# Per-group signalling of the edge-sum matmuls from TensorE to the VectorE accumulation (`add_edges`, `add_sums`, `s_sum`)

A Trainium2 kernel in raw Bass, reviewed for correctness before it was run.

## The reference

~~~python
import numpy as np
import jax
import jax.numpy as jnp
def _softmax(x, axis=-1):
    return jax.nn.softmax(x, axis=axis)
def _gelu(x):
    return jax.nn.gelu(x, approximate=True)
def _silu(x):
    return jax.nn.silu(x)
def _sigmoid(x):
    return jax.nn.sigmoid(x)
def _layernorm(x, axis=-1, eps=1e-05):
    m = jnp.mean(x, axis=axis, keepdims=True)
    v = jnp.var(x, axis=axis, keepdims=True)
    return (x - m) / jnp.sqrt(v + eps)
def _scatter_add(tgt, idx, src, axis=0):
    return tgt.at[idx].add(src)
def _segment_sum(src, seg, n):
    return jax.ops.segment_sum(src, seg, n)
kernel_name = 'mk_gnn_resnorm_d1_gnn_r8_da2d11'
def setup_inputs(seed: int=0):
    np.random.seed(seed)
    _w = jnp.asarray
    def _rec_inputs():
        import jax
        import jax.numpy as jnp
        _gk = jax.random.key(seed)
        x = -0.000202 + 1 * jax.random.normal(jax.random.fold_in(_gk, 1), (6250, 128), jnp.float32)
        src = jax.random.randint(jax.random.fold_in(_gk, 2), (100000,), 0, 6250, jnp.int32)
        dst = jnp.minimum((6250 * jax.random.uniform(jax.random.fold_in(_gk, 3), (100000,)) ** 2.0).astype(jnp.int32), 49999)
        _o = jnp.argsort(dst, stable=True)
        src = src[_o]
        dst = dst[_o]
        return (x, src, dst)
    x, src, dst = _rec_inputs()
    def _L0_gnn_setup():
        import jax, jax.numpy as jnp
        import numpy as np
        N_NODES, N_EDGES = (6250, 100000)
        NODE_D, MSG_D, OUT_D = (128, 128, 128)
        def _linear_params(key, d_in, d_out):
            kw, _ = jax.random.split(key)
            W = jax.random.normal(kw, (d_in, d_out), jnp.float32) * np.float32(1.0 / np.sqrt(d_in))
            b = jnp.zeros((d_out,), jnp.float32)
            return (W, b)
        key = jax.random.key(seed)
        ks = jax.random.split(key, 12)
        node_features = jax.random.normal(ks[0], (N_NODES, NODE_D), jnp.float32)
        src = jax.random.randint(ks[1], (N_EDGES,), 0, N_NODES, dtype=jnp.int32)
        dst = jax.random.randint(ks[2], (N_EDGES,), 0, N_NODES, dtype=jnp.int32)
        W_msg_1, b_msg_1 = _linear_params(ks[3], NODE_D, MSG_D)
        W_msg_2, b_msg_2 = _linear_params(ks[4], MSG_D, MSG_D)
        W_msg_3, b_msg_3 = _linear_params(ks[5], MSG_D, MSG_D)
        W_att_1, b_att_1 = _linear_params(ks[6], 2 * NODE_D, 1)
        W_att_2, b_att_2 = _linear_params(ks[7], 2 * NODE_D, 1)
        W_att_3, b_att_3 = _linear_params(ks[8], 2 * NODE_D, 1)
        W_c1, b_c1 = _linear_params(ks[9], MSG_D + NODE_D, OUT_D)
        W_c2, b_c2 = _linear_params(ks[10], OUT_D, OUT_D)
        return {'node_features': node_features, 'src': src, 'dst': dst, 'W_msg_1': W_msg_1, 'b_msg_1': b_msg_1, 'W_msg_2': W_msg_2, 'b_msg_2': b_msg_2, 'W_msg_3': W_msg_3, 'b_msg_3': b_msg_3, 'W_att_1': W_att_1, 'b_att_1': b_att_1, 'W_att_2': W_att_2, 'b_att_2': b_att_2, 'W_att_3': W_att_3, 'b_att_3': b_att_3, 'W_c1': W_c1, 'b_c1': b_c1, 'W_c2': W_c2, 'b_c2': b_c2}
    _L0_gnn_all = _L0_gnn_setup()
    _L0_gnn_in = {k: v for k, v in _L0_gnn_all.items() if k in ('W_msg_1', 'b_msg_1', 'W_msg_2', 'b_msg_2', 'W_msg_3', 'b_msg_3', 'W_att_1', 'b_att_1', 'W_att_2', 'b_att_2', 'W_att_3', 'b_att_3', 'W_c1', 'b_c1', 'W_c2', 'b_c2')}
    del _L0_gnn_all
    return {'x': x, 'src': src, 'dst': dst, 'L0_gnn_W_msg_1': _L0_gnn_in['W_msg_1'], 'L0_gnn_b_msg_1': _L0_gnn_in['b_msg_1'], 'L0_gnn_W_msg_2': _L0_gnn_in['W_msg_2'], 'L0_gnn_b_msg_2': _L0_gnn_in['b_msg_2'], 'L0_gnn_W_msg_3': _L0_gnn_in['W_msg_3'], 'L0_gnn_b_msg_3': _L0_gnn_in['b_msg_3'], 'L0_gnn_W_att_1': _L0_gnn_in['W_att_1'], 'L0_gnn_b_att_1': _L0_gnn_in['b_att_1'], 'L0_gnn_W_att_2': _L0_gnn_in['W_att_2'], 'L0_gnn_b_att_2': _L0_gnn_in['b_att_2'], 'L0_gnn_W_att_3': _L0_gnn_in['W_att_3'], 'L0_gnn_b_att_3': _L0_gnn_in['b_att_3'], 'L0_gnn_W_c1': _L0_gnn_in['W_c1'], 'L0_gnn_b_c1': _L0_gnn_in['b_c1'], 'L0_gnn_W_c2': _L0_gnn_in['W_c2'], 'L0_gnn_b_c2': _L0_gnn_in['b_c2']}
def reference(x, src, dst, L0_gnn_W_msg_1, L0_gnn_b_msg_1, L0_gnn_W_msg_2, L0_gnn_b_msg_2, L0_gnn_W_msg_3, L0_gnn_b_msg_3, L0_gnn_W_att_1, L0_gnn_b_att_1, L0_gnn_W_att_2, L0_gnn_b_att_2, L0_gnn_W_att_3, L0_gnn_b_att_3, L0_gnn_W_c1, L0_gnn_b_c1, L0_gnn_W_c2, L0_gnn_b_c2):
    import jax
    import jax.numpy as jnp
    def _L0_gnn_ref(node_features, src, dst, W_msg_1, b_msg_1, W_msg_2, b_msg_2, W_msg_3, b_msg_3, W_att_1, b_att_1, W_att_2, b_att_2, W_att_3, b_att_3, W_c1, b_c1, W_c2, b_c2):
        import jax, jax.numpy as jnp
        import numpy as np
        N_NODES, N_EDGES = (6250, 100000)
        NODE_D, MSG_D, OUT_D = (128, 128, 128)
        def _linear_params(key, d_in, d_out):
            kw, _ = jax.random.split(key)
            W = jax.random.normal(kw, (d_in, d_out), jnp.float32) * np.float32(1.0 / np.sqrt(d_in))
            b = jnp.zeros((d_out,), jnp.float32)
            return (W, b)
        h = node_features
        N = h.shape[0]
        hs = h[src]
        hd = h[dst]
        e = jnp.concatenate([hs, hd], axis=1)
        a1 = jnp.exp(jax.nn.relu(e @ W_att_1 + b_att_1))
        a2 = jnp.exp(jax.nn.relu(e @ W_att_2 + b_att_2))
        a3 = jnp.exp(jax.nn.relu(e @ W_att_3 + b_att_3))
        att1 = jax.ops.segment_sum(a1, dst, num_segments=N)
        att2 = jax.ops.segment_sum(a2, dst, num_segments=N)
        att3 = jax.ops.segment_sum(a3, dst, num_segments=N)
        avg_a = (a1 / att1[dst] + a2 / att2[dst] + a3 / att3[dst]) / 3.0
        m = avg_a * jax.nn.relu(jax.nn.relu(jax.nn.relu(hs @ W_msg_1 + b_msg_1) @ W_msg_2 + b_msg_2) @ W_msg_3 + b_msg_3)
        deg = jax.ops.segment_sum(jnp.ones((src.shape[0], 1), h.dtype), dst, num_segments=N)
        h_neigh = jax.ops.segment_sum(m, dst, num_segments=N) / jnp.maximum(deg, 1.0)
        hc = jnp.concatenate([h, h_neigh], axis=1)
        out = jax.nn.relu(hc @ W_c1 + b_c1) @ W_c2 + b_c2
        return out
    x = _layernorm(x + _L0_gnn_ref(x, src, dst, L0_gnn_W_msg_1, L0_gnn_b_msg_1, L0_gnn_W_msg_2, L0_gnn_b_msg_2, L0_gnn_W_msg_3, L0_gnn_b_msg_3, L0_gnn_W_att_1, L0_gnn_b_att_1, L0_gnn_W_att_2, L0_gnn_b_att_2, L0_gnn_W_att_3, L0_gnn_b_att_3, L0_gnn_W_c1, L0_gnn_b_c1, L0_gnn_W_c2, L0_gnn_b_c2), axis=-1)
    return x
_drawn_inputs = setup_inputs
def setup_inputs(seed=0):
    import zlib
    import numpy as np
    out = dict(_drawn_inputs(seed))
    spreads = {'L0_gnn_b_msg_1': (0.0, 0.8),
     'L0_gnn_b_msg_2': (0.0, 2.0),
     'L0_gnn_b_msg_3': (0.0, 2.0),
     'L0_gnn_b_c1': (0.0, 0.395),
     'L0_gnn_b_c2': (0.0, 0.305)}
    factors = {'L0_gnn_W_msg_1': 8.0,
     'L0_gnn_W_msg_2': 7.931,
     'L0_gnn_W_msg_3': 4.98,
     'L0_gnn_W_att_1': 8.0,
     'L0_gnn_W_att_2': 8.0,
     'L0_gnn_W_att_3': 8.0}
    for name, (base, spread) in spreads.items():
        noise = np.random.default_rng([zlib.crc32(name.encode()), seed]).standard_normal(out[name].shape)
        drawn = base * np.exp(spread * noise) if base else spread * noise
        out[name] = jnp.asarray(drawn.astype(out[name].dtype))
    for name, factor in factors.items():
        out[name] = (out[name] * factor).astype(out[name].dtype)
    return out
~~~

## The kernel before

This version passed the check below.

Parts that the change does not touch are left out, as marked.

~~~python
import itertools
import math
import numpy as np
import concourse.bass as bass
import concourse.mybir as mybir
from contextlib import ExitStack
P = 128
HEADS = 3
WIN = 48
TILES = 2
GROUP = TILES * P
ROW = P + HEADS
CHUNK = 4
COLS = CHUNK * P
UNIT = 8
DONE = float(1 << 20)
FAR = 64.0
BEYOND = 4096.0
PARTS = 3 * HEADS
CELL = 32
SUMS_AT = 64
FLT_MAX = 3.4028234663852886e38
EPS = 1e-5
DOWN = 2.0 ** 64
HOT = 3
HOT_GROUPS = 94
HOT_WIDTHS = (6, 9, 10)
PAIRS = 4
RING = 8
TWO, THREE = 2, 3
AHEAD = 3
NEAR = 6
HOTS = 4
Q_RING = 6
REGS = 16
# ... lines 36 to 52 left out
def gnn_program(nc, x, x_t, src, dst, w_first, w_rest, b_rows, table, hot_table, near_table, q_table, out, n_edges):
    f32, bf16, i32 = mybir.dt.float32, mybir.dt.bfloat16, mybir.dt.int32
    ALU, ACT, AX = mybir.AluOpType, mybir.ActivationFunctionType, mybir.AxisListType.X
# ... lines 56 to 78 left out
    COUNT_STEPS = -(-n_hot // PAIRS)
    HOT_AT = COUNT_STEPS + 2
    LONG = COUNT_STEPS
# ... lines 82 to 97 left out
    with ctx:
        def sb(name, shape, dt=f32):
            return ctx.enter_context(nc.sbuf_tensor(name, shape, dt))
        def sem(name):
            return ctx.enter_context(nc.semaphore(name))
# ... lines 103 to 137 left out
        FIN = max(6 * COLS, THREE * n_hot_w)
# ... lines 139 to 151 left out
        HOT_RING = PAIRS * TILES
# ... lines 153 to 186 left out
        WORK = 7536
# ... lines 188 to 200 left out
        bank = [ctx.enter_context(nc.psum_tensor(f"bank{i}", [P, 512], f32)) for i in range(8)]
# ... lines 202 to 204 left out
        T_RING = 5
# ... lines 206 to 217 left out
        COUNT_PIECES = 20
# ... lines 219 to 244 left out
        SPLIT_STEPS = 5
# ... lines 246 to 258 left out
        DIST_STEPS = 4
# ... lines 260 to 494 left out
        BLOCKS = 4
        hot_block, at = area(at, BLOCKS, 1 + ROW)
        assert at <= WORK
        LOGITS_BANK, SUM_BANKS, MASK_BANK, EXP_BANK, SIDE_BANKS = 1, (0, 2), 3, 4, (5, 6, 7)
        assert HOT * P <= HEADS * P and (HEADS + 1) * P <= 512
        LEFT_STEPS, LEFT_PE, LEFT_END = (0, 15, 16, 17), 18, 19
        assert LEFT_END < HOT_AT - 4 and LEFT_PE * PAIRS < n_hot
        COUNT_BANKS = SIDE_BANKS + (EXP_BANK,)
        FOUR = len(COUNT_BANKS)
        LEFT_FREE = (LEFT_PE + 1) * PAIRS - FOUR + 1
        LEFT_NEXT = (LEFT_PE + 1) * PAIRS
        LEFT_BANK = COUNT_BANKS[LEFT_NEXT % FOUR]
        hot_end = HOT_AT + n_blocks + 2
        HOT_ADDED = 3
        INDEX_STEPS = 5 + len(range(0, n_hot, CELL))
# ... lines 510 to 519 left out
        FINAL_EVERY, FINAL_STEPS = (4, 3), 8
        LAST, LAST_FROM = len(finals) - 1, 2
        A, B, C = LAST - 3, LAST - 2, LAST - 1
# ... lines 523 to 527 left out
        U = len(first_order)
# ... lines 529 to 542 left out
        LATE_AT = U - 20
# ... lines 544 to 603 left out
        s_ha = sem("s_ha")
        s_sum = sem("s_sum")
        s_acc = sem("s_acc")
        s_fxl = sem("s_fxl")
# ... lines 608 to 633 left out
        ADDED = HEADS - 1
# ... lines 635 to 667 left out
        def final_pe(pe, c, step, summed):
            b, nb = finals[c]
            at = first_slot(c)
            FIRST_BANK, SECOND_BANK, THIRD_BANK = final_banks(c)
# ... lines 672 to 715 left out
        FINAL_Y, FINAL_FIT = 3, 5
        def final_act(act, c, step):
            nb, two, at = finals[c][1], c % 2, first_slot(c)
            mine = slice(at, at + nb)
            FIRST_BANK, SECOND_BANK, THIRD_BANK = final_banks(c)
# ... lines 721 to 752 left out
        def final_dve(dve, c, step):
            nb, two, at = finals[c][1], c % 2, first_slot(c)
            mine = slice(at, at + nb)
            FIRST_BANK, SECOND_BANK, THIRD_BANK = final_banks(c)
# ... lines 757 to 771 left out
            elif step in (2, 3) and step - 1 <= len(halves(c)):
# ... lines 773 to 775 left out
                dve.wait_ge(of(s_fs, c), 3 * (rank(c) + 1))
                done = scaled_to(c, half) - ADDED * len(blocks)
                for k in range(1, HEADS):
                    if k >= 2:
                        dve.wait_ge(of(s_fv, c), done + (k - 1) * len(blocks))
                    for i in blocks:
                        dve.scalar_tensor_tensor(v_fin[:, at + i, :],
# ... lines 783 to 808 left out
            elif step == 6:
                dve.wait_ge(of(s_fd, c), 2 * (rank(c) + 1))
                near, fit, done = spread[:, two, mine], refine[:, mine], FINAL_FIT * rank(c)
                dve.tensor_tensor(fit, near, near, ALU.mult).then_inc(of(s_fi, c), 1)
                dve.wait_ge(of(s_fi, c), done + 1)
                dve.scalar_tensor_tensor(fit, moments[:, two, mine, 1], EPS, fit, ALU.add,
                                         ALU.mult).then_inc(of(s_fi, c), 1)
                dve.wait_ge(of(s_fi, c), done + 2)
                dve.tensor_scalar(fit, fit, -0.5, 1.5, ALU.mult, ALU.add).then_inc(of(s_fi, c), 1)
                dve.wait_ge(of(s_fi, c), done + 3)
                dve.tensor_tensor(near, near, fit, ALU.mult).then_inc(of(s_fi, c), 1)
                dve.wait_ge(of(s_fi, c), done + 4)
                dve.scalar_tensor_tensor(shift[:, two, mine], moments[:, two, mine, 0], -1.0, near, ALU.mult,
                                         ALU.mult).then_inc(of(s_fi, c), 1)
# ... lines 823 to 853 left out
        def edge_pass(first):
            order = first_order if first else again_order
            n_units = len(order)
            places = [2 if first and i < LONG else 1 for i in range(n_units)]
            place = [sum(places[:i]) for i in range(n_units)]
            def taken(i, ring):
                return sum(at < place[i] + places[i] - ring for at in place) - 1
            def uses(i, ring):
                return sum(place[n] % ring == place[i] % ring for n in range(i + 1))
            def groups_to(i):
                return sum(len(u) for u in order[:i + 1])
            def n_tiles(i):
                return len(order[i]) * TILES
            def width(i):
                return width_of(order[i][0])
            n_long = sum(n > 1 for n in places)
            assert all(n > 1 for n in places[:n_long])
# ... lines 871 to 875 left out
            def hot_of(i):
                at = place[i] % HOTS * COLS
                return hot[0:WIN, at:at + len(order[i]) * GROUP]
            def mask_of(i):
                return mask[:, i % THREE, 0:n_tiles(i) * width(i)].rearrange("p (t w) -> p t w", t=n_tiles(i))
# ... lines 881 to 890 left out
            def near_of(i):
                at = place[i] % NEAR * COLS
                return near[:, at:at + len(order[i]) * GROUP]
            def near_landed(eng, i):
                eng.wait_ge(s_near[place[i] % NEAR], 16 * uses(i, NEAR))
            def q_landed(eng, i):
                eng.wait_ge(s_qw[i % Q_RING], 16 * sum(len(order[n]) for n in range(i % Q_RING, i + 1, Q_RING)))
            def final_steps(i):
                if not first:
# ... lines 900 to 934 left out
            with Straight(nc) if first else nc.Block() as block:
                @block.gpsimd
                def _(pool):
                    if first:
                        for j in range(THREE):
                            pool.wait_ge(s_tab[j], 16 * len(range(j, n_chunks, THREE)))
                        pool.wait_ge(s_src, 16)
                    for n, u in enumerate(order):
                        if taken(n, RING) >= 0:
                            pool.wait_ge(s_sum, groups_to(taken(n, RING)))
                        for j, g in enumerate(u):
                            for h in range(TILES):
# ... lines 947 to 954 left out
                def _(sp):
                    def load_near(i):
                        n = len(order[i]) * GROUP
                        if taken(i, NEAR) >= 0:
                            near_used(sp, taken(i, NEAR))
                        at = order[i][0] * GROUP
                        sp.dma_start(near_of(i), near_table[at:at + n].partition_broadcast(WIN)).then_inc(
                            s_near[place[i] % NEAR], 16)
                    window = window_registers(sp)
                    def load_q(i):
                        if i >= Q_RING:
                            sp.wait_ge(s_q, i - Q_RING + 1)
                        for j, g in enumerate(order[i]):
                            node = window(g)
                            row = (node % P) * (n_blocks + 1) + node // P
# ... lines 970 to 975 left out
                        if b == 0:
                            sp.wait_ge(s_ones, 1)
                            for j in range(THREE):
                                sp.wait_ge(s_tab[j], 16 * len(range(j, n_chunks, THREE)))
                        sp.dma_start(hot_block[0:m, b % BLOCKS, 1:1 + ROW],
                                     table[b * P:b * P + m, :]).then_inc(s_hb[b % BLOCKS], 16)
                    load, load_late, load_behind, store, stored = final_sp(sp)
                    if not first:
                        store_distances(sp, s_prep, s_nt)
                    sp.wait_ge(s_nt1 if first else s_nt, 16)
                    full = sum(at + n <= NEAR for at, n in zip(place, places))
                    for i in range(full):
                        load_near(i)
                    if first:
                        store_parts(sp)
                    prepared(sp, 1)
                    if first:
                        sp.wait_ge(s_qt, 32)
                    for i in range(Q_RING - 2):
                        load_q(i)
                    HOT_STORES = HOT_AT // 2
                    loaded = full
                    for at in range(-AHEAD, n_steps):
                        while loaded < n_units and taken(loaded, NEAR) <= at + AHEAD:
                            load_near(loaded)
                            loaded += 1
                        if at + AHEAD + Q_RING - 2 < n_units:
                            load_q(at + AHEAD + Q_RING - 2)
                        if first and HOT_STORES <= at < HOT_STORES + HEADS:
                            k = at - HOT_STORES
                            for h in range(HOT):
                                to = (k * HOT + h) * P
                                sp.dma_start(column(hot_table[to:to + P]), per_node[:, h, k:k + 1]).then_inc(s_hl, 16)
                        if first and at == HOT_AT - 4:
                            sp.wait_ge(s_hl, 16 * HEADS * HOT)
                            sp.wait_ge(s_left, len(LEFT_STEPS) + 2)
                            sp.dma_start(hot_ld[:, :, :].rearrange("p k d -> p (k d)"),
                                         hot_table[:].partition_broadcast(P)).then_inc(s_hl, 16)
                        if first and 0 <= at - HOT_AT + 2 < n_blocks:
                            load_block(at - HOT_AT + 2)
                        if first and at == hot_end:
                            sp.wait_ge(s_hm, n_blocks)
                            for c in range(2):
                                load(c)
                            load_late()
                        for c, step in final_steps(at):
                            if step == 5:
                                load_behind(c)
                            if step == FINAL_STEPS - 1:
                                store(c)
                    for i in range(n_units - NEAR, n_units):
                        near_landed(sp, i)
                    for j in range(Q_RING):
                        q_landed(sp, n_units - 1 - (n_units - 1 - j) % Q_RING)
                @block.tensor
                def _(pe):
                    even = bank[SIDE_BANKS[0]]
                    distances_made(pe, 2)
                    for r in range(n_rows):
                        last = pe.transpose(even[0:1, r * P:(r + 1) * P], win_col[:, r:r + 1], ident[:, :])
                    last.then_inc(s_ptr, 1)
                    distances_made(pe, 3)
                    for h in range(TILES):
                        for r in range(n_rows):
                            last = pe.transpose(bank[h][:, r * P:(r + 1) * P],
                                                dist[:, r, h * P:(h + 1) * P], ident[:, :])
                        last.then_inc(s_ptr, 1)
                    prepared(pe, 1 + TILES)
                    def edge_q(i):
                        q_landed(pe, i)
                        one_hot_ready(pe, i)
                        if i >= 1:
                            pe.wait_ge(s_qs, i)
                        for t in range(n_tiles(i)):
                            last = pe.matmul(bank[LOGITS_BANK][:, t * PARTS:(t + 1) * PARTS],
                                             hot_of(i)[:, t * P:(t + 1) * P],
                                             q_win[0:WIN, i % Q_RING, t // TILES * PARTS:(t // TILES + 1) * PARTS],
                                             start=True, stop=True)
                        last.then_inc(s_q, 1)
                    def add_edges(i):
                        sums, rows_here, w = bank[SUM_BANKS[i % TWO]], rows_of(i), width(i)
                        pe.wait_ge(s_wt, i + 1)
                        if i >= TWO:
                            pe.wait_ge(s_acc, groups_to(i - TWO))
                        for j in range(len(order[i])):
                            at = j * (HEADS + 1) * w
                            for h in range(TILES):
                                t = j * TILES + h
                                pe.matmul(sums[:, at:at + HEADS * w], rows_here[:, t, 0:P], wt_of(i)[:, t, :],
                                          start=h == 0, stop=h == TILES - 1)
                            for h in range(TILES):
                                t = j * TILES + h
                                last = pe.matmul(sums[SUMS_AT:SUMS_AT + HEADS + 1, at + HEADS * w:at + HEADS * w + w],
                                                 a_col[:, i % THREE, t, :], mask_of(i)[:, t, :],
                                                 start=h == 0, stop=h == TILES - 1)
                        last.then_inc(s_sum, len(order[i]))
                    def count_edges(step):
                        for g in range(step * PAIRS, min((step + 1) * PAIRS, n_hot)):
                            n = width_of(g) * n_blocks
                            pe.wait_ge(s_lo, g // TWO + 1)
                            if g >= FOUR:
                                pe.wait_ge(s_cadd, g - FOUR + 1)
                            if g == LEFT_NEXT:
                                pe.wait_ge(s_left, len(LEFT_STEPS) + 1)
                            for h in range(TILES):
                                t = g * TILES + h
                                pe.wait_ge(s_oh, t + 1)
                                pe.matmul(bank[COUNT_BANKS[g % FOUR]][:, 0:n], hot_lo[:, t % HOT_RING, :],
                                          hot_comb[:, t % HOT_RING, 0:n], start=h == 0,
                                          stop=h == TILES - 1).then_inc(s_ct, 1)
                    def hot_edges(b):
                        m = block_nodes(b)
                        rows_here = hot_block[0:m, b % BLOCKS, 0:1 + P]
                        if b == 0:
                            pe.wait_ge(s_cadd, n_hot)
                            for h in range(HOT):
                                pe.matmul(bank[SIDE_BANKS[h]][:, 0:HEADS * (P + 1)], zero_col[:, 0:1].to_broadcast([P, P]),
                                          zero_col[:, 0:1].to_broadcast([P, HEADS * (P + 1)]), start=True, stop=False)
                        pe.wait_ge(s_hb[b % BLOCKS], 16 * (b // BLOCKS + 1))
                        pe.wait_ge(s_hw, HEADS * (b + 1))
                        for h in range(HOT):
                            for k in range(HEADS):
                                last = pe.matmul(bank[SIDE_BANKS[h]][:, k * (P + 1):(k + 1) * (P + 1)],
                                                 hot_wt[0:m, b % THREE, k, h * P:(h + 1) * P], rows_here,
                                                 start=False, stop=b == n_blocks - 1 and k == HEADS - 1)
                        last.then_inc(s_hm, 1)
                    def turn_hot():
                        pe.wait_ge(s_hd, 2)
                        for h in range(HOT):
                            pe.wait_ge(s_hc, h + 1)
                            to = bank[SIDE_BANKS[h]]
                            for k in range(HEADS):
                                pe.transpose(to[:, k * P:(k + 1) * P], hot_out[:, h, k, 1:1 + P], ident[:, :])
                            sums = to[SUMS_AT:SUMS_AT + HEADS + 1, HEADS * P:(HEADS + 1) * P]
                            for d in range(most):
                                at = most - d + h * P
                                pe.matmul(sums, tally_rows[0:n_hot, d, :], start_hot[0:n_hot, at:at + P],
                                          start=d == 0, stop=False)
                            pe.matmul(sums[0:HEADS, :], hot_out[:, h, :, 0], ident[:, :], start=False,
                                      stop=True).then_inc(s_hp, 1)
                    edge_q(0)
                    edge_q(1)
                    pe.wait_ge(s_fill, 1)
                    for i in range(n_steps):
                        if i < n_units:
                            add_edges(i)
                        if i + 2 < n_units:
                            edge_q(i + 2)
                        if first and i < COUNT_STEPS:
                            count_edges(i)
                        if i == LEFT_PE:
                            pe.wait_ge(s_left, len(LEFT_STEPS))
                            if first:
                                pe.wait_ge(s_cadd, LEFT_FREE)
                            pe.transpose(bank[LEFT_BANK][0:1, 0:P], least[:, :], ident[:, :]).then_inc(s_least, 1)
                        if first and 0 <= i - HOT_AT - 2 < n_blocks:
                            hot_edges(i - HOT_AT - 2)
                        if first and i == hot_end:
                            turn_hot()
                        for c, step in final_steps(i):
                            final_pe(pe, c, step, groups_to(ready[c]))
                @block.scalar
                def _(act):
                    def hot_logits(b, k):
                        m = block_nodes(b)
                        if b == 0:
                            act.wait_ge(s_hl, 16 * (HEADS * HOT + 1))
                            act.wait_ge(s_cadd, n_hot)
                        act.wait_ge(s_hb[b % BLOCKS], 16 * (b // BLOCKS + 1))
                        n = HEADS * b + k
                        if n >= TWO:
                            act.wait_ge(s_he, n - TWO + 1)
                        act.activation(hot_logit[0:m, n % TWO, :], hot_ld[0:m, k, :], ACT.Relu,
                                       bias=hot_block[0:m, b % BLOCKS, 1 + P + k:2 + P + k]).then_inc(s_hr, 1)
                    def hot_exp(b, k):
                        m, n = block_nodes(b), HEADS * b + k
                        act.wait_ge(s_hr, n + 1)
                        if n >= 1:
                            act.wait_ge(s_hw, n)
                        act.activation(bank[EXP_BANK][0:m, 0:hot_nodes], hot_logit[0:m, n % TWO, :],
                                       ACT.Exp).then_inc(s_he, 1)
                    def one_hot(i):
                        if by_dve(i):
                            return
                        before, n = made_by(i, False), len(order[i]) * GROUP
                        near_landed(act, i)
                        if taken(i, HOTS) >= 0:
                            act.wait_ge(s_q, taken(i, HOTS) + 1)
                        for h in range(-(-n // COLS)):
                            here = slice(h * COLS, min((h + 1) * COLS, n))
                            of = gap[0:WIN, 0:here.stop - here.start]
# ... lines 1167 to 1244 left out
                def _(dve):
# ... lines 1246 to 1319 left out
                        if b >= THREE:
                            dve.wait_ge(s_hm, b - THREE + 1)
                        dve.scalar_tensor_tensor(hot_wt[0:m, b % THREE, k, :], bank[EXP_BANK][0:m, 0:hot_nodes],
                                                 FLT_MAX, counts[0:m, b, :], ALU.min, ALU.mult).then_inc(s_hw, 1)
                    def copy_hot():
                        dve.wait_ge(s_hm, n_blocks)
                        for h in range(HOT):
                            dve.tensor_copy(hot_out[:, h, :, :], bank[SIDE_BANKS[h]][:, 0:HEADS * (P + 1)].rearrange(
                                "p (k f) -> p k f", k=HEADS)).then_inc(s_hc, 1)
                    def add_hot(done):
                        dve.wait_ge(s_acc, done)
                        for h in range(HOT):
                            nodes = slice(h * P, (h + 1) * P)
                            dve.wait_ge(s_hp, h + 1)
                            of = bank[SIDE_BANKS[h]]
                            dve.tensor_tensor(acc[:, 0:HEADS, nodes], acc[:, 0:HEADS, nodes],
                                              of[:, 0:HEADS * P].rearrange("p (k d) -> p k d", k=HEADS),
                                              ALU.add).then_inc(s_ha, 1)
                            dve.tensor_tensor(sums_all[:, nodes], sums_all[:, nodes],
                                              of[SUMS_AT:SUMS_AT + HEADS + 1, HEADS * P:(HEADS + 1) * P],
                                              ALU.add).then_inc(s_ha, 1)
                        dve.wait_ge(s_ha, 2 * HOT)
                    def one_hot(i):
                        if taken(i, HOTS) >= 0:
                            dve.wait_ge(s_q, taken(i, HOTS) + 1)
                        near_landed(dve, i)
                        dve.tensor_scalar(hot_of(i), near_of(i), less_col[0:WIN, 0:1], 0.0, ALU.add, ALU.is_equal).then_inc(s_eq, 1)
                    def left(step):
                        dve.wait_ge(s_left, step)
                        if first and step == 1:
                            tally_done()
                        if step == 0:
                            last = dve.tensor_tensor(hit[:, :, :], dst_left[:, :, :],
                                                     win_col[:, :].unsqueeze(2).to_broadcast([P, n_rows, GROUP]),
                                                     ALU.subtract)
                        elif step == 1:
                            last = dve.tensor_tensor(hit[:, :, :], hit[:, :, :],
                                                     wide[:, :].unsqueeze(2).to_broadcast([P, n_rows, GROUP]),
                                                     ALU.is_lt)
                        elif step == 2:
                            last = dve.scalar_tensor_tensor(dst_left[:, :, :], hit[:, :, :], DONE, dst_left[:, :, :],
                                                            ALU.mult, ALU.add)
                        else:
                            last = dve.tensor_reduce(least[:, :], dst_left[:, :, :].rearrange("p r e -> p (r e)"),
                                                     AX, ALU.min)
                        last.then_inc(s_left, 1)
                    def another_pass():
                        dve.wait_ge(s_least, 1)
                        dve.tensor_reduce(least_all[:, :], bank[LEFT_BANK][0:1, 0:P], AX,
                                          ALU.min).then_inc(s_left, 1)
                        dve.wait_ge(s_left, len(LEFT_STEPS) + 1)
                        if first:
                            dve.scalar_tensor_tensor(more[:, :], least_all[:, :], DONE, late[:, :],
                                                     ALU.is_lt, ALU.max).then_inc(s_left, 1)
                        else:
                            dve.tensor_scalar(more[:, :], least_all[:, :], DONE, None, ALU.is_lt).then_inc(s_left, 1)
                    window = window_registers(dve)
                    def masks(i):
                        u = order[i]
                        if i >= THREE:
                            dve.wait_ge(s_sum, groups_to(i - THREE))
                        n, w = n_tiles(i), width(i)
                        at = dst_t[:, u[0]:u[-1] + 1, :].rearrange("p g h -> p (g h)")
                        dve.tensor_tensor(mask_of(i),
                                          columns[:, 0:w].unsqueeze(1).to_broadcast([P, n, w]),
                                          at.unsqueeze(2).to_broadcast([P, n, w]),
                                          ALU.is_equal).then_inc(s_mask, 1)
                    def logits_of(i):
                        n = n_tiles(i)
                        mine = logit[:, i % TWO, 0:n * HEADS].rearrange("p (t k) -> p t k", k=HEADS)
                        dve.wait_ge(s_q, i + 1)
                        dve.tensor_reduce(mine, bank[LOGITS_BANK][:, 0:n * PARTS].rearrange(
                            "p (t j k) -> p t k j", j=3, k=HEADS), AX, ALU.add).then_inc(s_qs, 1)
                        rows_landed(dve, i)
                        dve.wait_ge(s_qs, i + 1)
                        dve.tensor_tensor(mine, mine, rows_of(i)[:, 0:n, P:ROW], ALU.add).then_inc(s_lg, 1)
                    def weights(i):
                        n, w = n_tiles(i), width(i)
                        dve.wait_ge(s_exp, i + 1)
                        if wt_user(i) >= 0:
                            dve.wait_ge(s_sum, groups_to(wt_user(i)))
                        dve.tensor_scalar(a_col[:, i % THREE, 0:n, 0:HEADS],
                                          expo[:, i % TWO, 0:n * HEADS].rearrange("p (t k) -> p t k", k=HEADS),
                                          1.0, FLT_MAX, ALU.max, ALU.min).then_inc(s_a, 1)
                        dve.wait_ge(s_mcopy, i + 1)
                        dve.wait_ge(s_a, i + 1)
                        dve.tensor_tensor(wt_of(i).rearrange("p t (k w) -> p t k w", w=w),
                                          bank[MASK_BANK][:, 0:n * w].rearrange("p (t w) -> p t w", t=n).unsqueeze(
                                              2).to_broadcast([P, n, HEADS, w]),
                                          a_col[:, i % THREE, 0:n, 0:HEADS].unsqueeze(3).to_broadcast(
                                              [P, n, HEADS, w]), ALU.mult).then_inc(s_wt, 1)
                    def add_sums(i):
                        w = width(i)
                        if first and i == 0:
                            dve.wait_ge(s_zero, zeroed)
                        dve.wait_ge(s_sum, groups_to(i))
                        for j, g in enumerate(order[i]):
                            start = window(g)
                            done = groups_to(i) - len(order[i]) + j
                            if done >= 1:
                                dve.wait_ge(s_acc, done)
                            sums, at = bank[SUM_BANKS[i % TWO]], j * (HEADS + 1) * w
                            here = acc[:, :, bass.ds(start, w)]
                            dve.tensor_tensor(here, here, sums[:, at:at + (HEADS + 1) * w].rearrange(
                                "p (k w) -> p k w", w=w), ALU.add).then_inc(s_acc, 1)
                    masks(0)
                    if n_units > 1:
                        masks(1)
                    logits_of(0)
                    weights(0)
                    for i in range(n_steps):
                        hot_step = first and 0 <= i - HOT_AT - 1 < n_blocks
                        if hot_step:
                            hot_weights(i - HOT_AT - 1, 0)
                        if i + 1 < n_units:
                            logits_of(i + 1)
                        if first and 0 <= i - 1 < COUNT_STEPS:
                            add_counts(i - 1)
                        if first and i < COUNT_STEPS:
                            one_hots(i)
                        if i + 2 < n_units:
                            masks(i + 2)
                        if i + 1 < n_units:
                            weights(i + 1)
                        if hot_step:
                            hot_weights(i - HOT_AT - 1, 1)
                        if i + AHEAD < n_units and by_dve(i + AHEAD):
                            one_hot(i + AHEAD)
                        if hot_step:
                            hot_weights(i - HOT_AT - 1, 2)
                        if i >= 1:
                            add_sums(i - 1)
                        if i == n_units - 1:
                            add_sums(i)
                        if first and i == LATE_AT:
                            late_bias(dve)
                        for c, step in final_steps(i):
                            final_dve(dve, c, step)
                        if first and i == hot_end:
                            copy_hot()
                        if first and i == hot_end + 1:
                            add_hot(groups_to(i - 1))
                        if i in LEFT_STEPS:
                            left(LEFT_STEPS.index(i))
                        if first and i == LEFT_STEPS[0]:
                            tally_hot()
                        if i == LEFT_END:
                            another_pass()
                            if first:
                                dve.memset(hot_block[:, :, 0:1], 1.0).then_inc(s_ones, 1)
        more_reg = nc.alloc_registers("more")
        def more_known(eng):
            eng.wait_ge(s_left, len(LEFT_STEPS) + 2)
        def branch(finish=None):
            nc.regs_load(more_reg, more[0:1, 0:1])
            if finish:
                finish()
            nc.br_cmp(more_reg, 0, on_true="pass_end", on_false="pass_again", comp_op="IS_EQ",
                      engines=mybir.ALL_ENGINES)
        edge_pass(first=True)
        for eng in (nc.tensor, nc.scalar, nc.vector, nc.gpsimd, nc.sync):
            more_known(eng)
        branch(final_sp(nc.sync)[-1])
        with nc.body("pass_again", valid_engines=mybir.ALL_ENGINES):
            nc.all_engine_barrier()
            nc.gpsimd.dma_reset(range(s_first.num, s_last.num + 1))
            nc.all_engine_barrier(sems_to_clear=range(s_first.num, s_last.num + 1))
            edge_pass(first=False)
            with nc.Block() as block:
                @block.tensor
                def _(pe):
                    for c in range(len(finals)):
                        for step in range(FINAL_STEPS):
                            final_pe(pe, c, step, None)
                @block.scalar
                def _(act):
                    for c in range(len(finals)):
                        for step in range(FINAL_STEPS):
                            final_act(act, c, step)
                @block.vector
                def _(dve):
                    late_bias(dve)
                    for c in range(len(finals)):
                        for step in range(FINAL_STEPS):
                            final_dve(dve, c, step)
                @block.sync
                def _(sp):
                    load, load_late, load_behind, store, stored = final_sp(sp)
                    load_late()
                    for c in range(2):
                        load(c)
                    for c in range(len(finals)):
                        load_behind(c)
                        store(c)
                    stored()
            branch()
        nc.switch_bb("pass_end")
_INS = ["x", "src", "dst",
# ... lines 1518 to 1542 left out
def kernel(**inputs):
# ... lines 1544 to 1547 left out
    for name, v in laid_out({name: np.asarray(inputs[name]) for name in _INS}).items():
        arrays[f"in_{name}"] = np.ascontiguousarray(v)
        a[name] = nc.dram_tensor(f"in_{name}", v.shape, mybir.dt.from_np(v.dtype), kind="ExternalInput").ap()
    n, d = inputs["x"].shape
    table = nc.dram_tensor("message_table", (n, ROW), mybir.dt.float32, kind="Internal").ap()
    hot_table = nc.dram_tensor("hot_logits", (HEADS * HOT * P,), mybir.dt.float32, kind="Internal").ap()
    n_near = -(-inputs["src"].shape[0] // (GROUP * P)) * GROUP * P
    near_table = nc.dram_tensor("near_nodes", (n_near,), mybir.dt.bfloat16, kind="Internal").ap()
    q_table = nc.dram_tensor("logit_parts", ((P + WIN) * (-(-n // P) + 1), PARTS), mybir.dt.bfloat16, kind="Internal").ap()
    out = nc.dram_tensor("out", (n, d), mybir.dt.float32, kind="ExternalOutput").ap()
# ... lines 1558 to 1562 left out
~~~

## The change

Each unit of edge groups is summed by matmuls into one PSUM bank, and VectorE then adds each group's columns into its window of `acc`. This version raises `s_sum` by one after each group instead of by the whole unit's count after the unit. `add_sums` waits for exactly the group it is about to add, so VectorE can add the first group while TensorE still works on the next. The semaphore's total per unit stays the same, so the other waits on `groups_to(...)` keep their meaning.

~~~diff
--- before.py
+++ after.py
@@ -1067,9 +1067,9 @@
                                 t = j * TILES + h
                                 last = pe.matmul(sums[SUMS_AT:SUMS_AT + HEADS + 1, at + HEADS * w:at + HEADS * w + w],
                                                  a_col[:, i % THREE, t, :], mask_of(i)[:, t, :],
                                                  start=h == 0, stop=h == TILES - 1)
-                        last.then_inc(s_sum, len(order[i]))
+                            last.then_inc(s_sum, 1)
                     def count_edges(step):
                         for g in range(step * PAIRS, min((step + 1) * PAIRS, n_hot)):
                             n = width_of(g) * n_blocks
                             pe.wait_ge(s_lo, g // TWO + 1)
@@ -1411,12 +1411,12 @@
                     def add_sums(i):
                         w = width(i)
                         if first and i == 0:
                             dve.wait_ge(s_zero, zeroed)
-                        dve.wait_ge(s_sum, groups_to(i))
                         for j, g in enumerate(order[i]):
                             start = window(g)
                             done = groups_to(i) - len(order[i]) + j
+                            dve.wait_ge(s_sum, done + 1)
                             if done >= 1:
                                 dve.wait_ge(s_acc, done)
                             sums, at = bank[SUM_BANKS[i % TWO]], j * (HEADS + 1) * w
                             here = acc[:, :, bass.ds(start, w)]
~~~

## The check

The check is the build for the chip, then a run in the instruction-level simulator with its race detector on. The run must end, and the outputs must be finite and agree with the reference within bounds. The ways it can end:

A. it passes
B. a data race: two accesses to the same memory (SBUF, PSUM or DRAM) that nothing orders, a PSUM bank conflict among them
C. a semaphore race: a wait that different increments can meet, or an increment or clear that is not ordered with a wait and can change what the wait sees
D. deadlock or hang: instructions wait on each other for ever, whether the build finds the cycle, the simulator stops, or the run times out
E. NaN or inf turns up in an output or on the way
F. wrong values: finite, but they differ from the reference by more than the check allows
G. a read of memory that was never written or still holds another tile's data, or an access out of bounds
H. the build refuses the kernel: no space, an operand or instruction that the hardware rules do not allow, or a check of the builder such as low-precision accumulation
I. the chip stops the program with an error

## The review, before the run

**Counts on `s_sum`.** `last.then_inc(s_sum, 1)` sits inside `for j`, after the second `for h` loop, so it fires `len(order[i])` times per unit. The total after unit i is still `groups_to(i)`. The new wait is `done + 1`, with `done = groups_to(i) - len(order[i]) + j`. For a two-group unit with 10 groups before it, the waits are 11 and 12. Only PE raises the semaphore, in program order, so no wait can be met by a wrong increment. The waits in `masks`, `weights` and the Pool gather use `groups_to` of whole units and are unchanged. No wait exceeds the increments issued before it, and no cycle is added.

**Group's own data.** The signal is on the last of the group's four matmuls, and PE finishes matmuls in order. The columns `at:at + (HEADS + 1) * w` of group j are therefore complete when VectorE reads them. Group j+1's `start=h == 0` clears accumulate bits, not data, so group j's finished values survive. Values are safe as far as addresses go.

**The PSUM bank.** All groups of a unit share `bank[SUM_BANKS[i % TWO]]`, at column offsets `j * (HEADS + 1) * w`. Group j+1's first matmul writes all 128 partitions of that bank. The VectorE add of group j reads all 128 partitions of the same bank. The Trainium skill's PSUM page says two engines must not be in one bank and quadrant together, even at disjoint columns. The old code ruled this out with one wait for `groups_to(i)` and one increment at the unit's end. Banks 0 and 2 alternate between units, not between groups, so they do not help here.

**Does something else still order it?** In steady state, yes. At VectorE step i, `masks(i + 2)` waits for `groups_to(i - 1)` before `add_sums(i - 1)` runs. Also, `logits_of(i + 1)` waits for `s_q` at i + 2, and that `edge_q(i + 1)` follows `add_edges(i - 1)` in PE order. Either one covers the whole unit.

**The tail.** Let U be `n_units`. At step U-2 `masks` is skipped, but `logits_of(U-1)` still covers unit U-3. At step U-1 both guards are skipped: `i + 1 < n_units` and `i + 2 < n_units` are false. `add_sums(U-2)` and then `add_sums(U-1)` run with only the per-group wait.

PE starts `add_edges(U-1)` once `s_wt` reaches U and `s_acc` reaches `groups_to(U-3)`, both raised in VectorE step U-2. So PE is working on the last unit at about the time VectorE reaches it. With two groups, VectorE passes the wait for group 0 and reads the bank, while nothing keeps PE from issuing group 1's matmuls into it. The `s_acc` wait in `add_edges` concerns unit i-2 only.

**Do the last units hold two groups?** A one-place unit spans `COLS` = 512 edges, which is two groups of 256. `4 * 48 * 2` = 384 columns fit one bank. An odd group count could leave one single-group unit, but unit U-2 is exposed too. The left-out `first_order` or a wait in the final steps could close this. No shown line does.

**Other checks.** Bank reuse across units still waits on `s_acc` at `groups_to(i - TWO)`. The `acc` windows are serialised by `dve.wait_ge(s_acc, done)`. Shapes, dtypes, the `s_zero` guard and numerics are untouched. The second pass is built the same way and has the same tail, if it runs.

**Least trusted:** `dve.wait_ge(s_sum, done + 1)` for the last two units, against the next group's matmuls in the same bank.

A 15%, B 78%, C 2%, D 1%, E 0.5%, F 1.5%, G 0.5%, H 0.5%, I 1%.

Forecast: B.

## The result

The version failed with a data race.

~~~text
PsumBankConflict: PSUM bank conflict (core 0): DVE READ(bank0) and the earlier PE WRITE(bank0) both use PSUM bank 0, partitions 0-31, and nothing orders them: the earlier instruction is PE instruction #2872 and engine DVE is only synchronized with PE instructions through #2870. Two engines may not access one 2048-byte PSUM bank within the same 32-partition quadrant at the same time, reads included and whether or not their bytes overlap (here partitions 0-127 on PE and 0-127 on DVE): the bank is one single-ported RAM per partition and the hardware does not arbitrate. On trn2 the NEFF runs to completion and NRT reports TRAINIUM_NC_ERROR_TYPE_PSUM_COLLISION (NRT_EXEC_COMPLETED_WITH_ERR, code 1004), a colliding read can return corrupted data and a colliding Activation or DVE write is mostly dropped; measured for every pairing of a PE write, an Activation read or write and a DVE read or write in one block, clean across quadrants and across banks. Order the two with a semaphore wait, or put them on different banks. (neuron-cc's scheduler fences such pairs, in a pass concourse does not run; Tile serializes the accesses to each PSUM bank.)
Prior Instruction I-11076 :  PE Matmult out=[dt.float32@bank0_set+192:[[512, 128], [1, 144]]] in=[dt.float32@work_set+5200:[[7536, 128], [1, 144]], dt.float32@work_set+2489:[[7536, 128], [1, 128]]] start_tensor_calc=False stop_tensor_calc=True tile_size=(128, 128) tile_position=(0, 0) 
Current Instruction I-19833 : DVE TensorTensor out=[dt.float32@acc_set:R[DVE_tmp_19836][[25216, 128], [6304, 4], [1, 48]]] in=[dt.float32@acc_set:R[DVE_tmp_19836][[25216, 128], [6304, 4], [1, 48]], dt.float32@bank0_set:[[512, 128], [1, 192]]] op=AluOpType.add  update:S[s_acc]++1
~~~

## Why

**The fault.** The change replaces one wait per unit, `dve.wait_ge(s_sum, groups_to(i))`, with one wait per group, `dve.wait_ge(s_sum, done + 1)`. Every group of a unit is summed into the same bank, `bank[SUM_BANKS[i % TWO]]`, at column offset `j * (HEADS + 1) * w`. The new wait proves only that the groups up to j are complete. It says nothing of PE's matmuls for group j+1, which go to other columns of that bank on the same partitions.

**Reading the message.** The VectorE instruction reads 192 columns of bank 0 from offset 0. With w = 48, `(HEADS + 1) * w` is 192, so this is the add of group j = 0. The PE instruction writes 144 columns at `bank0_set+192`. That is `at` for j = 1 and a width of `HEADS * w`, so it is the rows matmul of group 1. The flags `start_tensor_calc=False stop_tensor_calc=True` make it the h = 1 matmul.

The instruction numbers agree if each matmul call is one numbered instruction. The incremented matmul of group 0 (mask, h = 1) is followed by group 1's rows matmul for h = 0 and then for h = 1. That is a distance of two, as from #2870 to #2872. VectorE had learned of PE's progress only as far as group 0's increment.

**Why most trips were still ordered.** At VectorE step i, `logits_of(i + 1)` runs before `add_sums(i - 1)` and waits for `s_q` at i + 2. PE raises that in `edge_q(i + 1)`, which it issues after `add_edges(i - 1)`. So the whole unit i - 1 is complete before any of it is added. This holds while `i + 1 < n_units`, which covers units up to `n_units - 3`.

At step `n_units - 1` both `logits_of` and `masks` are skipped. In the shown lines, `add_sums(n_units - 2)` and `add_sums(n_units - 1)` then have only the per-group wait on PE's matmuls. PE's own wait, `pe.wait_ge(s_acc, groups_to(i - TWO))`, concerns the unit two back and does not hold group 1 until group 0 is added. By the shown lines the conflict therefore belongs to one of the last two units of a pass. Bank 0 means that its index is even.

**Repair (not run).** No repair is shown. The smallest is to put `dve.wait_ge(s_sum, groups_to(i))` back before the `for j` loop. VectorE then reads the bank only after PE's last write of the unit, and PE's next sums there, in unit i + 2 where there is one, already wait on `s_acc`. This cures the collision rather than hiding it, since it orders the two engines on the bank itself.

The increment line alone is not the fault. `last.then_inc(s_sum, 1)` per group reaches the same total at the end of each unit and may stay or be reverted. With the full wait it brings nothing to `add_sums`. The version before, with both old lines, passed.

**Not settled.** The message does not say which of the last two units it was. `n_steps`, `first_order` and parts of the final steps are left out, so the end-of-pass reading rests on the printed loops. Whether the second pass would fail in the same way is not run.

## On a chip

It can do harm on a chip: the Trainium skill's PSUM page records that a TensorE write and a VectorE read in one bank and quadrant at the same time raise `PSUM_COLLISION` (status 1004) and mostly return wrong data to the reader, at disjoint columns too. Whether the two accesses actually overlap in time at this place on a chip is not shown.

## The review in hindsight

The review chose B and named the cause. The deciding step was to treat the bank, not the columns, as the thing to be ordered: "Banks 0 and 2 alternate between units, not between groups, so they do not help here."

It then asked whether another wait still covered the whole unit. It found `logits_of(i + 1)` in steady state, and followed the guards to the end: "At step U-1 both guards are skipped". Stopping at the steady state would have led to a pass.

The message fits its account: group 0 is read at columns 0 to 191, and nothing orders that read with the write of group 1 from column 192. It spoke mainly of the last unit but said that unit U-2 is exposed as well, which is as far as the printed evidence goes. It shows no real flaw.

## What to carry to other kernels

When a wait is made finer, from a batch to its pieces, ask whether the pieces share a PSUM bank. Disjoint columns of one bank still collide when TensorE writes one piece while VectorE reads another on the same 32-partition quadrant. Then look for other waits that happen to restore the order, and check that they still run in the last trips, where guards such as `i + 1 < n_units` switch them off. An ordering that holds only through a neighbouring stage's wait ends when that stage drains.
